# Binarised 3x3 convolution with residual, then a top-k-gated feed-forward layer

A Trainium2 kernel in raw Bass, and a series of changes to it. Each change is traced through the code, then its result is given.

Each image is handled as `NCH` = 7 chunks of `T` = 448 tokens, channels on the 128 partitions. Phase 1 centres the input, takes signs, convolves with signed weights on the Tensor engine and stores the result in f16 while batch statistics are collected. Phase 2 walks `POS` = 56 positions per image: ACT applies batch norm and ReLU into `zr`, Pool adds that to `xb`, and the chunks are then transposed, normalised, routed and sent through the hidden layers. Images alternate between two copies of `xb`, `y16`, `base` and `yo`, and the `pairs` helper runs the steady part as a hardware loop over two images. All order between engines and DMAs comes from explicit semaphores, most of whose counts are computed from image and chunk.

## The inputs

The reference program's inputs, by name, type and shape:

~~~text
x: float32 [32, 128, 56, 56]
L0_conv_w: float32 [128, 128, 3, 3]
L0_conv_b: float32 [128]
L0_conv_gamma: float32 [128]
L0_conv_beta: float32 [128]
L0_ffn_attention_mask: float32 [8, 1, 1, 2048]
L0_ffn_wr: float32 [128, 1]
L0_ffn_br: float32 [1]
L0_ffn_w1: float32 [128, 512]
L0_ffn_b1: float32 [512]
L0_ffn_w2: float32 [512, 128]
L0_ffn_b2: float32 [128]
~~~

## The kernel

This version passes the check below. Parts that the changes do not touch are left out, as marked.

~~~python
import numpy as np
import concourse.bass as bass
from concourse import mybir
from contextlib import ExitStack
C = 128
SIDE = 56
TOK = SIDE * SIDE
ROWS = 8
T = ROWS * SIDE
NCH = TOK // T
TAPS = 9
PAD = SIDE + 2
TILE = 112
NT = TOK // TILE
TPG = T // TILE
HID = 512
NB = HID // C
TOP = max(1, int(0.5 * TOK)) - 1
HALF = (NCH + 1) // 2
CAND = 16
SUB = C // CAND
SLEN = TOK // SUB
ROUNDS = 8
MR_ROWS, MR_COLS = 98, 32
EPS = 1e-5
PIECES = 3
T_SCALE = 1024.0
W_TOP = 2.0 ** 14
K_ID, K_CEN, K_STRI, K_TRIU, K_ONES, K_CAND, K_CIDX, K_MHALF, K_END = (
    0, 128, 256, 384, 416, 544, 560, 561, 561 + NT)
def constants():
    t = np.zeros((C, K_END), np.float32)
    p, q = np.arange(C)[:, None], np.arange(C)[None, :]
    t[:, K_ID:K_ID + C] = p == q
    t[:, K_CEN:K_CEN + C] = (p == q) - 1.0 / C
    t[:, K_CAND:K_CAND + CAND - 1] = p % CAND == q[:, 1:CAND]
    t[:, K_STRI:K_STRI + C] = p < q
    t[:, K_TRIU:K_TRIU + MR_COLS] = p <= q[:, :MR_COLS]
    t[:, K_ONES:K_ONES + C] = 1.0
    t[:, K_CIDX] = np.arange(C) % CAND
    t[:, K_MHALF:K_END] = -0.5
    return t
POS = 2 * NB * NCH
RELU_AT = [9, 14, 18, 22, 37, 39, 45]
TRANSPOSE_AT = [1, 3, 4, 5, 9, 10, 11]
VAR_AT = 14
STAT_AT = 23
NORM_AT = [31, 39, 47, 54, 63, 71, 76]
BASE_AT = [34, 42, 52, 58, 65, 73, 79]
ROUTER_AT = [15, 16, 17, 20, 21, 23, 27]
COUNT_AT = [35, 39, 42, 46, 50, 53, 58, 61]
MASK_AT = 66
SCAN_AT = 69
OUT_AT = [19, 24, 29, 33, 38, 45, 52]
def block_kernel(nc, consts, x_in, cw_in, cb_in, gamma_in, beta_in, wr_in, br_in, w1_in, b1_in,
# ... lines 56 to 58 left out
    ALU = mybir.AluOpType
    ACT = mybir.ActivationFunctionType
    AX = mybir.AxisListType
    x_v = x_in.rearrange("b c h w -> (b c) (h w)")
    out_v = out.rearrange("b c h w -> (b c) (h w)")
    y_dram = nc.dram_tensor("y_int", [n_img * C, TOK], f16).ap()
    w_dram = nc.dram_tensor("w_row", [n_img, TOK], f32).ap()
    with ExitStack() as ctx:
        def sb(name, shape, dt):
            return ctx.enter_context(nc.sbuf_tensor(name, shape, dt))
        def sem(name):
            return ctx.enter_context(nc.semaphore(name))
        kt = sb("kt", [C, K_END], f32)
        ident = kt[:, K_ID:K_ID + C]
        centre_r = sb("centre_r", [C, C], f32r)
        ones_b = sb("ones_b", [C, C], bf16)
# ... lines 75 to 79 left out
        b1c = sb("b1c", [C, NB], f32)
        cols = sb("cols", [C, 8], f32)
        cb_c, gamma_c, beta_c, b2_c, wr_c, br_c = (cols[:, i:i + 1] for i in range(6))
        wsel_h = sb("wsel_h", [C, 2 * C], f16)
        wsel_l = sb("wsel_l", [C, 2 * C], f16)
        wr_s = sb("wr_s", [C, 1], f32)
        norms = sb("norms", [C, 2], f32)
        roots = sb("roots", [C, 2], f32)
        up = sb("up", [C, 2], f32)
        undo = sb("undo", [C, 2], f32)
        sm = sb("sm", [C, 32], f32)
        (bound, abs_sum, bn_ve, bn_r, mean_y, bias_d) = (sm[:, i:i + 1] for i in range(6))
        half = sm[:, 6:8]
        squares = sm[:, 8:10]
        wmean = sm[:, 16:16 + TAPS]
        bn_mv = sm[:, 26:28]
        ident_b = sb("ident_b", [C, C], bf16)
        steps = sb("steps", [C, ROUNDS], f32)
        candc = sb("candc", [C, ROUNDS], f32)
        neg_b = sb("neg_b", [C, 1], f32)
        cand0 = sb("cand0", [C, 1], f32)
        alpha = sb("alpha", [C, 1], f32)
        bn_s = sb("bn_s", [C, 1], f32)
        bn_t = sb("bn_t", [C, 1], f32)
        xb = [sb(f"xb{b}", [C, TOK], f32) for b in range(2)]
        y16 = [sb(f"y16{b}", [C, TOK], f16) for b in range(2)]
        base = [sb(f"base{b}", [C, TOK], f32) for b in range(2)]
        yo = [sb(f"yo{b}", [C, TOK], f32) for b in range(2)]
        th = sb("th", [C, TOK], f16)
        tl = sb("tl", [C, TOK], f16)
        sg = [yo[b][:, 0:PAD * PAD // 2].bitcast(bf16).rearrange("p (r w) -> p r w", w=PAD) for b in range(2)]
        bnst = base[0][:, 0:n_img * NCH * 6].rearrange("p (g s) -> p g s", s=6)
        xh = [sb(f"xh{b}", [C, T], f32r) for b in range(2)]
        xl = [sb(f"xl{b}", [C, T], f32r) for b in range(2)]
        zr = [sb(f"zr{b}", [C, T], f32) for b in range(2)]
        ur = [sb(f"ur{b}", [C, T], f32) for b in range(2)]
        tr = [sb(f"tr{b}", [C, T], f32) for b in range(2)]
        hs = [sb(f"hs{b}", [C, NB, T], f32) for b in range(2)]
        cw, cwc = (o[:, TOK - C * TAPS:TOK] for o in yo)
        cwa = base[1][:, 0:C * TAPS]
        cws = base[1][:, C * TAPS:C * TAPS * 3 // 2].bitcast(bf16).rearrange("o (t i) -> o t i", i=C)
        w1_f = base[1][:, 2 * C * TAPS:2 * C * TAPS + HID]
        rows = sb("rows", [C, TOK], bf16)
# ... lines 123 to 140 left out
        ps = ctx.enter_context(nc.psum_tensor("ps", [C, 8, 512], f32))
        H_BANK, Y_BANK, T_BANK, BC0, BC1 = 0, 4, 5, 6, 7
        CEN_BANK, CONV_BANK = 0, 2
# ... lines 144 to 150 left out
        prep = sem("prep")
        prep_pool = sem("prep_pool")
        squares_ready = sem("squares_ready")
        squares_summed = sem("squares_summed")
        bound_ready = sem("bound_ready")
        bound_rooted = sem("bound_rooted")
        cw_centred = sem("cw_centred")
        abs_summed = sem("abs_summed")
        cw_signed = sem("cw_signed")
        cw_transposed = sem("cw_transposed")
        tables_ready = sem("tables_ready")
        var_bn_ready = sem("var_bn_ready")
        bn_rooted = sem("bn_rooted")
        cw_ready = sem("cw_ready")
        border_clear = sem("border_clear")
        x_in_s = [sem(f"x_in{b}") for b in range(2)]
        xh_ready = sem("xh_ready")
        split_ready = sem("split_ready")
        centred = sem("centred")
        signed = sem("signed")
        conv_done = sem("conv_done")
        y_copied = sem("y_copied")
        bn_taken = sem("bn_taken")
        y_saved = [sem(f"y_saved{b}") for b in range(2)]
        coef_ready = sem("coef_ready")
        xy_in = [[sem(f"xy_in{b}_{part}") for part in range(2)] for b in range(2)]
        relu_ready = sem("relu_ready")
        x1_ready = sem("x1_ready")
        transposed = sem("transposed")
        stats_taken = sem("stats_taken")
        stat_step = sem("stat_step")
        var_ready = sem("var_ready")
        rstd_ready = sem("rstd_ready")
        mr_ready = sem("mr_ready")
        stat_rows = sem("stat_rows")
        rms_h = sem("rms_h")
        rms_ready = sem("rms_ready")
        norm_rows_in = sem("norm_rows_in")
        bc_stats = sem("bc_stats")
        u_ready = sem("u_ready")
        t_ready = sem("t_ready")
        base_ready = sem("base_ready")
        th_ready = sem("th_ready")
        tl_ready = sem("tl_ready")
        w_done = sem("w_done")
        w_taken = sem("w_taken")
        w_saved = sem("w_saved")
        w_search_in = sem("w_search_in")
        w_mask_in = sem("w_mask_in")
        part_counts = sem("part_counts")
        counts_summed = sem("counts_summed")
        search_step = sem("search_step")
        mask_step = sem("mask_step")
        ties_ready = sem("ties_ready")
        ties_t = sem("ties_t")
        ties_copied = sem("ties_copied")
        ties_scanned = sem("ties_scanned")
        gate_ready = sem("gate_ready")
        gate_rows_in = sem("gate_rows_in")
        bc_gate = sem("bc_gate")
        h_done = sem("h_done")
        h_ready = sem("h_ready")
        y_done = sem("y_done")
        y_taken = sem("y_taken")
        gated = sem("gated")
        out_ready = sem("out_ready")
        out_saved = [sem(f"out_saved{b}") for b in range(2)]
        def wait_count(eng, semaphore, value):
            if not (isinstance(value, int) and value <= 0):
                eng.wait_ge(semaphore, value)
        def pairs(eng, body, first, last, lo, hi):
            for n in range(lo, first):
                body(n, n % 2)
            turns = (last - first) // 2
            with eng.Fori(0, turns) as k:
                body(k * 2 + first, first % 2)
                body(k * 2 + (first + 1), (first + 1) % 2)
            for n in range(first + 2 * turns, hi):
                body(n, n % 2)
        def is_int(n):
            return isinstance(n, int)
        def has(n, low=0, high=n_img):
            return not is_int(n) or low <= n < high
        def cut(t, c, size=T):
            return t[:, c * size:(c + 1) * size]
        LOW_PART_AT = [p + 1 for p in NORM_AT]
        def due(table, shift, n, b, pos):
            steps = [table] if is_int(table) else table
            found = []
            for at, m, mb in ((pos, n + shift, (b + shift) % 2), (pos + POS, n + shift - 1, (b + shift + 1) % 2)):
                if at in steps and has(m):
                    found.append((m, mb, steps.index(at)))
            return found
        def done(table, shift, n, pos):
            steps = [table] if is_int(table) else table
            if is_int(n):
                return sum((m - shift) * POS + p < n * POS + pos for m in range(n_img) for p in steps)
            return (n + shift) * len(steps) + (sum(p < pos for p in steps) - sum(p - POS >= pos for p in steps))
        MASK_STEPS = 9
        PART = (slice(0, HALF * T), slice(HALF * T, TOK))
# ... lines 251 to 254 left out
        def _(sp):
            sp.dma_start(cw, cw_in.rearrange("o i h w -> o (i h w)")).then_inc(cw_loaded, 16)
            sp.dma_start(xb[0][:, 0:HALF * T], x_v[0:C, 0:HALF * T]).then_inc(x0_begun, 16)
            sp.dma_start(xb[0][:, HALF * T:TOK], x_v[0:C, HALF * T:TOK]).then_inc(x_in_s[0], 16)
            sp.dma_start(xb[1][:, :], x_v[C:2 * C, :]).then_inc(x_in_s[1], 16)
            sp.dma_start(w1_f, w1_in).then_inc(params_in, 16)
            sp.dma_start(w2_c[:, :, :], w2_in.rearrange("(n p) d -> p n d", p=C)).then_inc(params_in, 16)
# ... lines 262 to 268 left out
            def load_x(n, b, part):
                sp.dma_start(xb[b][:, PART[part]], x_v[bass.ds(n * C, C), PART[part]]).then_inc(xy_in[b][part], 16)
            def load_y(n, b, part):
                sp.dma_start(y16[b][:, PART[part]], y_dram[bass.ds(n * C, C), PART[part]]
                             ).then_inc(xy_in[b][part], 16)
            def phase1(n, b):
                sp.wait_ge(split_ready, (n + 1) * NCH)
                if has(n + 2):
                    sp.dma_start(xb[b][:, :], x_v[bass.ds((n + 2) * C, C), :]).then_inc(x_in_s[b], 16)
                else:
                    for part in range(2):
                        load_x(n + 2 - n_img, b, part)
                sp.wait_ge(y_copied, (n + 1) * NCH)
                sp.dma_start(y_dram[bass.ds(n * C, C), :], y16[b][:, :]).then_inc(y_saved[b], 16)
# ... lines 283 to 288 left out
            def store(n, b, part):
                sp.wait_ge(out_ready, n * NCH + (HALF, NCH)[part])
                sp.dma_start(out_v[bass.ds(n * C, C), PART[part]], yo[b][:, PART[part]]).then_inc(out_saved[b], 16)
# ... lines 292 to 309 left out
                    sp.dma_start(w_dram[bass.ds(n, 1), :].rearrange("a (c t) -> (a c) t", t=T),
                                 wrow[:, :]).then_inc(w_saved, 16)
                    sp.wait_ge(w_saved, (n + 1) * 16)
                    w_n = w_dram[bass.ds(n, 1), :]
                    sp.dma_start(wse[:, :], w_n.rearrange("a (s t) -> s a t", s=SUB).to_broadcast([SUB, CAND, SLEN])
                                 ).then_inc(w_search_in, 16)
                    sp.dma_start(wk[:, :], w_n.rearrange("a (r t) -> (a r) t", t=MR_COLS)).then_inc(w_mask_in, 16)
                if has(n + 2, 2):
                    sp.wait_ge(base_ready, (n + 1) * NCH)
                    load_x(n + 2, b, 1)
                    load_y(n + 2, b, 1)
                if has(n - 1):
                    store(n - 1, 1 - b, 0)
                    store(n - 1, 1 - b, 1)
            pairs(sp, phase2, *P2, -2, n_img + 1)
            for b in range(2):
                sp.wait_ge(out_saved[b], 32 * (n_img // 2))
        @block.gpsimd
        def _(pool):
            for b in range(2):
                nc.gpsimd.memset(sg[b], 0.0).then_inc(border_clear, 1)
            nc.gpsimd.memset(wsel_h[:, :], 0.0).then_inc(prep_pool, 1)
            nc.gpsimd.memset(wsel_l[:, :], 0.0).then_inc(prep_pool, 1)
            pool.wait_ge(bound_ready, 1)
            nc.gpsimd.tensor_tensor(roots[:, :], norms[:, :], half, ALU.pow).then_inc(bound_rooted, 1)
            pool.wait_ge(var_bn_ready, 1)
            nc.gpsimd.tensor_tensor(bn_r, bn_ve, kt[:, K_MHALF:K_MHALF + 1], ALU.pow).then_inc(bn_rooted, 1)
            def residual(n, b, c):
                pool.wait_ge(relu_ready, n * NCH + c + 1)
                nc.gpsimd.tensor_tensor(cut(xb[b], c), cut(xb[b], c), zr[(b + c) % 2][:, :],
                                        ALU.add).then_inc(x1_ready, 1)
            def low_part(n, b, c):
                pool.wait_ge(th_ready, n * NCH + c + 1)
                nc.gpsimd.tensor_tensor(cut(tl, c), tr[(b + c) % 2][:, :], cut(th, c),
                                        ALU.subtract).then_inc(tl_ready, 1)
            def add_base(m, b, c):
                g = m * NCH + c
                pool.wait_ge(gated, g + 1)
                pool.wait_ge(base_ready, g + 1)
                nc.gpsimd.tensor_tensor(cut(yo[b], c), cut(yo[b], c), cut(base[b], c),
                                        ALU.add).then_inc(out_ready, 1)
            def phase2(n, b):
                for pos in range(POS):
                    for m, mb, _ in due(VAR_AT + 1, 1, n, b, pos):
                        pool.wait_ge(var_ready, m + 1)
                        nc.gpsimd.tensor_tensor(rm[:, 0, :], stw[:, 5, :], kt[0:TILE, K_MHALF:K_END],
                                                ALU.pow).then_inc(rstd_ready, 1)
                    for m, mb, c in due(RELU_AT, 2, n, b, pos):
                        residual(m, mb, c)
                    for m, mb, c in due(LOW_PART_AT, 1, n, b, pos):
                        if has(m - 1):
                            pool.wait_ge(h_done, ((m - 1) * NCH + c + 1) * NB)
                            pool.wait_ge(w_done, m)
                        low_part(m, mb, c)
                    for m, mb, c in due([p + 1 for p in OUT_AT], -1, n, b, pos):
                        add_base(m, mb, c)
            pairs(pool, phase2, *P2, -2, n_img + 1)
        @block.scalar
        def _(act):
            act.dma_start(kt[:, :], consts).then_inc(kt_loaded, 16)
            act.wait_ge(cw_centred, 1)
            nc.scalar.activation(cwa, cwc, ACT.Abs, accum_out=abs_sum).then_inc(abs_summed, 1)
            nc.scalar.activation(cws, cwc.rearrange("o (i t) -> o t i", t=TAPS),
                                 ACT.Sign).then_inc(cw_signed, 1)
            for t in range(TAPS):
                act.wait_ge(cw_transposed, t + 1)
                nc.scalar.activation(cwT[:, t, :], ps[:, t % 2, 0:C // 2].bitcast(bf16),
                                     ACT.Copy).then_inc(cw_ready, 1)
            def sign(n, b, c):
                g = n * NCH + c
                act.wait_ge(centred, g + 1)
                if c == 0:
                    if has(n - 2):
                        act.wait_ge(conv_done, (n - 1) * NCH)
                    if is_int(n) and n < 2:
                        act.wait_ge(border_clear, n + 1)
                bank = CEN_BANK + (b + c) % 2
                nc.scalar.activation(sg[b][:, 1 + c * ROWS:1 + (c + 1) * ROWS, 1:1 + SIDE],
                                     ps[:, bank, 0:T].rearrange("p (r w) -> p r w", w=SIDE),
                                     ACT.Sign).then_inc(signed, 1)
            for c in range(NCH):
                sign(0, 0, c)
            def phase1(n, b):
                for c in range(NCH):
                    act.wait_ge(conv_done, n * NCH + c + 1)
                    if c == 0 and has(n - 2):
                        act.wait_ge(y_saved[b], (n - b) * 8)
                        act.wait_ge(bn_taken, (n - 1) * NCH)
                    nc.scalar.activation(cut(y16[b], c), ps[:, CONV_BANK + (b + c) % 2, 0:T],
                                         ACT.Copy).then_inc(y_copied, 1)
                    if has(n + 1):
                        sign(n + 1, 1 - b, c)
            pairs(act, phase1, 3, n_img - 1, 0, n_img)
            act.wait_ge(coef_ready, 2)
            def phase2(n, b):
                for pos in range(POS):
                    slot, j = divmod(pos, 2 * NB)
                    if j < NB and has(n):
                        g = n * NCH + slot
                        act.wait_ge(h_done, g * NB + j + 1)
                        if j == 0:
                            wait_count(act, y_done, g - 1)
                        nc.scalar.activation(hs[(b + slot) % 2][:, j, :], ps[:, H_BANK + j, 0:T],
                                             ACT.Gelu_apprx_tanh, bias=b1c[:, j:j + 1],
                                             scale=undo[:, 1:2]).then_inc(h_ready, 1)
                    if j == 2 * NB - 1 and (has(n) and slot > 0 or slot == 0 and has(n - 1)):
                        c = (slot - 1) % NCH
                        m, mb = (n, b) if slot > 0 else (n - 1, 1 - b)
                        act.wait_ge(y_done, m * NCH + c + 1)
                        if c == 0 and has(m - 2):
                            act.wait_ge(out_saved[mb], (m - mb) * 16)
                        nc.scalar.activation(cut(yo[mb], c), ps[:, Y_BANK, 0:T], ACT.Identity,
                                             bias=b2_c).then_inc(y_taken, 1)
                    for m, mb, c in due(RELU_AT, 2, n, b, pos):
                        if c in (0, HALF):
                            act.wait_ge(xy_in[mb][c // HALF], (m - mb) * 16 + 32)
                        wait_count(act, x1_ready, m * NCH + c - 1)
                        nc.scalar.activation(zr[(mb + c) % 2][:, :], cut(y16[mb], c), ACT.Relu,
                                             bias=bn_t[:, :], scale=bn_s[:, :]).then_inc(relu_ready, 1)
                    for m, mb, c in due(LOW_PART_AT, 1, n, b, pos):
                        if has(m - 1):
                            act.wait_ge(h_done, ((m - 1) * NCH + c + 1) * NB)
                            act.wait_ge(w_done, m)
                        act.wait_ge(t_ready, m * NCH + c + 1)
                        nc.scalar.activation(cut(th, c), tr[(mb + c) % 2][:, :], ACT.Copy).then_inc(th_ready, 1)
            pairs(act, phase2, *P2, -2, n_img + 1)
        @block.vector
        def _(dve):
            done = [0]
            def link(ins):
                done[0] += 1
                ins.then_inc(prep, 1)
                dve.wait_ge(prep, done[0])
            V = nc.vector
            dve.wait_ge(kt_loaded, 16)
            V.tensor_copy(ident_b[:, :], ident).then_inc(tables_ready, 1)
            V.tensor_copy(centre_r[:, :], kt[:, K_CEN:K_CEN + C]).then_inc(tables_ready, 1)
            def split(n, b, c):
                g = n * NCH + c
                if is_int(n) and n == 0:
                    if c in (0, HALF):
                        dve.wait_ge(x_in_s[0] if c else x0_begun, 16)
                elif c == 0:
                    dve.wait_ge(x_in_s[b], (n - b) * 8 + 16)
                wait_count(dve, centred, g - 1)
                V.tensor_copy(xh[(b + c) % 2][:, :], cut(xb[b], c)).then_inc(xh_ready, 1)
            def split_low(n, b, c):
                dve.wait_ge(xh_ready, n * NCH + c + 1)
                V.tensor_tensor(xl[(b + c) % 2][:, :], cut(xb[b], c), xh[(b + c) % 2][:, :].bitcast(f32),
                                ALU.subtract).then_inc(split_ready, 1)
            dve.wait_ge(cw_loaded, 16)
            link(V.tensor_reduce(wmean, cw.rearrange("o (i t) -> o t i", t=TAPS), AX.X, ALU.add))
            link(V.tensor_scalar(wmean, wmean, 1.0 / C, None, ALU.mult))
            cw3 = cw.rearrange("o (i t) -> o i t", t=TAPS)
# ... lines 464 to 471 left out
            def batch_stats(n, b, c):
                g = n * NCH + c
                dve.wait_ge(y_copied, g + 1)
                V.bn_stats(bnst[:, bass.ds(g, 1), :], cut(y16[b], c)).then_inc(bn_taken, 1)
            def phase1(n, b):
                for c in range(NCH):
                    if has(n + 1):
                        split(n + 1, 1 - b, c)
                        split_low(n + 1, 1 - b, c)
                    if c:
                        batch_stats(n, b, c - 1)
                    elif has(n - 1):
                        batch_stats(n - 1, 1 - b, NCH - 1)
            phase1(0, 0)
            dve.wait_ge(params_in, 16 * N_PARAMS)
            V.tensor_copy(cand_sel[:, :], kt[:, K_CAND:K_CAND + CAND - 1])
            V.tensor_copy(ones_b[:, :], kt[:, K_ONES:K_ONES + C])
            V.memset(half, 0.5)
            V.tensor_tensor(squares[:, 0:1], wr_c, wr_c, ALU.mult)
            link(V.tensor_tensor(w1_s[:, :], w1_f, w1_f, ALU.mult))
            V.tensor_reduce(squares[:, 1:2], w1_s[:, :], AX.X, ALU.add).then_inc(squares_ready, 1)
            phase1(1, 1)
            dve.wait_ge(squares_summed, 1)
            link(V.tensor_scalar(norms[:, :], ps[:, BC0, 0:2], float(C), 1e-30, ALU.mult, ALU.add))
            V.tensor_scalar(norms[:, 1:2], norms[:, 1:2], 1.0 / C, None, ALU.mult).then_inc(bound_ready, 1)
            phase1(2, 0)
# ... lines 498 to 504 left out
            link(V.tensor_scalar(wr_s[:, :], wr_c, up[:, 0:1], None, ALU.mult))
            dve.wait_ge(prep_pool, 2)
            V.tensor_copy(w1_h[:, :], w1_s[:, :])
            link(V.tensor_copy(wsel_h[:, C:C + 1], wr_s[:, :]))
# ... lines 509 to 526 left out
            link(V.tensor_scalar(bn_ve, bn_mv[:, 1:2], alpha[:, :], alpha[:, :], ALU.mult, ALU.mult))
            V.tensor_scalar(bn_ve, bn_ve, EPS, None, ALU.add).then_inc(var_bn_ready, 1)
            link(V.tensor_tensor(bias_d, cb_c, mean_y, ALU.subtract))
            dve.wait_ge(bn_rooted, 1)
            link(V.tensor_tensor(bn_r, bn_r, gamma_c, ALU.mult))
            V.tensor_tensor(bn_s[:, :], bn_r, alpha[:, :], ALU.mult).then_inc(coef_ready, 1)
            V.scalar_tensor_tensor(bn_t[:, :], bias_d, bn_r, beta_c, ALU.mult, ALU.add).then_inc(coef_ready, 1)
            def tile_stats(m, c):
                dve.wait_ge(transposed, m * NCH + c + 1)
                for i in range(TPG):
                    last = V.bn_stats(st[:, c * TPG + i, :], ps[0:TILE, BC0 + c % 2, i * C:(i + 1) * C])
                last.then_inc(stats_taken, 1)
            STAT_STEPS = 6
            mean2, dif, m2sum, sq, var_c, ve_c = (stw[:, i, :] for i in range(6))
            def link_stat(ins, m, j):
                ins.then_inc(stat_step, 1)
                dve.wait_ge(stat_step, m * STAT_STEPS + j)
            def token_variance(m):
                dve.wait_ge(stats_taken, (m + 1) * NCH)
                V.tensor_tensor(mean2, st[:, :, 1], st[:, :, 4], ALU.add)
                link_stat(V.tensor_tensor(dif, st[:, :, 1], st[:, :, 4], ALU.subtract), m, 1)
                V.tensor_tensor(m2sum, st[:, :, 2], st[:, :, 5], ALU.add)
                link_stat(V.tensor_tensor(sq, dif, dif, ALU.mult), m, 2)
                link_stat(V.scalar_tensor_tensor(var_c, sq, C / 4.0, m2sum, ALU.mult, ALU.add), m, 3)
                V.tensor_scalar(ve_c, var_c, 1.0 / C / T_SCALE ** 2, EPS / T_SCALE ** 2, ALU.mult,
                                ALU.add).then_inc(var_ready, 1)
            def mean_over_std(m):
                dve.wait_ge(rstd_ready, m + 1)
                V.scalar_tensor_tensor(rm[:, 1, :], mean2, 0.5, rm[:, 0, :], ALU.mult, ALU.mult).then_inc(mr_ready, 1)
            def split_stats(m):
                dve.wait_ge(stat_rows, m + 1)
                src = ps[0:NT, BC0, 0:2 * C].rearrange("j (q p) -> j q p", q=2)[:, :, 0:TILE]
                link_stat(V.tensor_copy(rms[:, 0, :, :], src), m, 4)
                link_stat(V.tensor_tensor(rrest[:, :, :], src, rms[:, 0, :, :], ALU.subtract), m, 5)
                link_stat(V.tensor_copy(rms[:, 1, :, :], rrest[:, :, :]), m, 6)
                V.tensor_tensor(rms[:, 2, :, :], rrest[:, :, :], rms[:, 1, :, :], ALU.subtract).then_inc(rms_ready, 1)
            def scale_tokens(m, b, c):
                g = m * NCH + c
                ring = (b + c) % 2
                dve.wait_ge(bc_stats, 2 * g + 1)
                V.tensor_tensor(ur[ring][:, :], cut(xb[b], c), ps[:, BC0, 0:T], ALU.mult).then_inc(u_ready, 1)
            def centre_tokens(m, b, c):
                g = m * NCH + c
                ring = (b + c) % 2
                dve.wait_ge(bc_stats, 2 * g + 2)
                dve.wait_ge(u_ready, g + 1)
                wait_count(dve, th_ready, g - 1)
                wait_count(dve, tl_ready, g - 1)
                V.tensor_tensor(tr[ring][:, :], ur[ring][:, :], ps[:, BC1, 0:T], ALU.subtract).then_inc(t_ready, 1)
            def token_base(m, b, c):
                g = m * NCH + c
                ring = (b + c) % 2
                dve.wait_ge(t_ready, g + 1)
                if has(m - 2):
                    dve.wait_ge(out_ready, (m - 2) * NCH + c + 1)
                V.scalar_tensor_tensor(cut(base[b], c), tr[ring][:, :], 1.0 / T_SCALE, cut(xb[b], c), ALU.mult,
                                       ALU.add).then_inc(base_ready, 1)
            def take_router(n):
                dve.wait_ge(w_done, n + 1)
                if has(n - 1):
                    dve.wait_ge(w_saved, n * 16)
                V.tensor_scalar(wrow[:, :], ps[0:NCH, T_BANK, 0:T], undo[0:NCH, 0:1], br_c[0:NCH, :],
                                ALU.mult, ALU.add).then_inc(w_taken, 1)
            SEARCH_STEPS = 3 * ROUNDS - 1
            def count_above(n, r):
                if r == 0:
                    dve.wait_ge(w_search_in, (n + 1) * 16)
                else:
                    dve.wait_ge(search_step, n * SEARCH_STEPS + 3 * r)
                with nc.allow_low_precision(reason="integers up to SLEN"):
                    V.tensor_scalar(junk[:, :], wse[:, :], cand0[:, :] if r == 0 else cand_c, None, ALU.is_ge,
                                    ALU.add, accum_out=cnt_c[:, :]).then_inc(part_counts, 1)
            def choose(n, r):
                dve.wait_ge(counts_summed, n * ROUNDS + r + 1)
                V.tensor_scalar(reached[:, :], cnt_ps, float(TOP), None, ALU.is_ge, ALU.add,
                                accum_out=idx_c).then_inc(search_step, 1)
            def raise_end(n, r):
                dve.wait_ge(search_step, n * SEARCH_STEPS + 3 * r + 1)
                V.tensor_scalar(lo_c, idx_c, steps[:, r:r + 1], neg_b[:, :] if r == 0 else lo_c,
                                ALU.mult, ALU.add).then_inc(search_step, 1)
            def next_candidate(n, r):
                dve.wait_ge(search_step, n * SEARCH_STEPS + 3 * r + 2)
                if r + 1 < ROUNDS:
                    V.tensor_scalar(cand_c, lo_c, candc[:, r + 1:r + 2], None, ALU.add).then_inc(search_step, 1)
            above, at_least, ties, keep, chosen, gate = (mk[:, i, :] for i in range(6))
            R = slice(0, MR_ROWS)
            def link_mask(ins, n, j):
                ins.then_inc(mask_step, 1)
                dve.wait_ge(mask_step, n * MASK_STEPS + j)
            def find_ties(n):
                dve.wait_ge(w_mask_in, (n + 1) * 16)
                V.tensor_scalar(at_least, wk[:, :], lo_c[R, :], 0.0, ALU.subtract, ALU.is_ge)
                link_mask(V.tensor_scalar(above, wk[:, :], lo_c[R, :], steps[R, ROUNDS - 1:ROUNDS],
                                          ALU.subtract, ALU.is_ge), n, 1)
                link_mask(V.tensor_tensor(ties, at_least, above, ALU.subtract), n, 2)
                V.tensor_reduce(rowg_c[R, :], above, AX.X, ALU.add)
                V.tensor_reduce(rowe_c[R, :], ties, AX.X, ALU.add).then_inc(ties_ready, 1)
            def copy_ties(n):
                dve.wait_ge(ties_t, n + 1)
                V.tensor_copy(et[:, :], ps[0:MR_COLS, T_BANK, 0:MR_ROWS])
                V.tensor_copy(off_c[R, :], off_ps).then_inc(ties_copied, 1)
            def gates(n):
                dve.wait_ge(ties_scanned, n + 1)
                dve.wait_ge(ties_copied, n + 1)
                link_mask(V.tensor_scalar(keep, ps[R, T_BANK, C:C + MR_COLS], off_c[R, :], float(TOP),
                                          ALU.add, ALU.is_le), n, 3)
                link_mask(V.tensor_tensor(keep, keep, ties, ALU.mult), n, 4)
                link_mask(V.tensor_tensor(chosen, above, keep, ALU.add), n, 5)
                link_mask(V.tensor_tensor(gate, chosen, wk[:, :], ALU.mult), n, 6)
                link_mask(V.tensor_copy(mks[:, 0, :], gate), n, 7)
                link_mask(V.tensor_tensor(grest[:, :], gate, mks[:, 0, :], ALU.subtract), n, 8)
                link_mask(V.tensor_copy(mks[:, 1, :], grest[:, :]), n, 9)
                V.tensor_tensor(mks[:, 2, :], grest[:, :], mks[:, 1, :], ALU.subtract).then_inc(gate_ready, 1)
            def apply_gate(m, b, c):
                g = m * NCH + c
                dve.wait_ge(bc_gate, g + 1)
                dve.wait_ge(y_taken, g + 1)
                V.tensor_tensor(cut(yo[b], c), cut(yo[b], c), ps[:, BC1, 0:T], ALU.mult).then_inc(gated, 1)
            def phase2(n, b):
                for pos in range(POS):
# ... lines 647 to 678 left out
                    for m, mb, r in rounds:
                        if r + 1 < ROUNDS:
                            count_above(m, r + 1)
                        else:
                            find_ties(m)
            pairs(dve, phase2, *P2, -1, n_img + 1)
        @block.tensor
        def _(pe):
            M = nc.tensor.matmul
# ... lines 688 to 694 left out
            def centre(n, b, c):
                g = n * NCH + c
                pe.wait_ge(split_ready, g + 1)
                wait_count(pe, signed, g - 1)
                bank = ps[:, CEN_BANK + (b + c) % 2, 0:T]
                M(bank, centre_r[:, :], xh[(b + c) % 2][:, :], start=True, stop=False)
                M(bank, centre_r[:, :], xl[(b + c) % 2][:, :], start=False, stop=True).then_inc(centred, 1)
            def conv(n, b, c):
                g = n * NCH + c
                pe.wait_ge(signed, n * NCH + min(c + 2, NCH))
                wait_count(pe, y_copied, g - 1)
                bank = ps[:, CONV_BANK + (b + c) % 2, 0:T].rearrange("p (r w) -> p r w", w=SIDE)
                for t in range(TAPS):
                    dy, dx = divmod(t, 3)
                    last = M(bank, cwT[:, t, :], sg[b][:, c * ROWS + dy:c * ROWS + dy + ROWS, dx:dx + SIDE],
                             start=t == 0, stop=t == TAPS - 1)
                last.then_inc(conv_done, 1)
            for c in range(NCH):
                centre(0, 0, c)
            def phase1(n, b):
                for c in range(NCH):
                    conv(n, b, c)
                    if has(n + 1):
                        centre(n + 1, 1 - b, c)
            phase1(0, 0)
            pe.wait_ge(squares_ready, 1)
            M(ps[:, BC0, 0:2], kt[:, K_ONES:K_ONES + C], squares, start=True, stop=True).then_inc(squares_summed, 1)
            pairs(pe, phase1, *P1, 1, n_img)
            pe.wait_ge(y_copied, n_img * NCH)
            pe.wait_ge(bn_taken, n_img * NCH)
            def transposes(m, b, c, n, pos):
                pe.wait_ge(x1_ready, m * NCH + c + 1)
                wait_count(pe, t_ready if c % 2 else u_ready, done(NORM_AT, 1, n, pos))
                if c % 2:
                    wait_count(pe, gated, done(OUT_AT, -1, n, pos))
                if c > 1:
                    pe.wait_ge(stats_taken, m * NCH + c - 1)
                for i in range(TPG):
                    lo = c * T + i * TILE
                    last = nc.tensor.transpose(ps[0:TILE, BC0 + c % 2, i * C:(i + 1) * C], xb[b][:, lo:lo + TILE], ident)
                last.then_inc(transposed, 1)
            def router(n, b, c):
                pe.wait_ge(tl_ready, n * NCH + c + 1)
                if c == 0 and has(n - 1):
                    pe.wait_ge(mask_step, (n - 1) * MASK_STEPS + 3)
                bank = ps[:, T_BANK, 0:T]
                for i, (w, t) in enumerate(((wsel_h, th), (wsel_h, tl), (wsel_l, th))):
                    last = M(bank, w[:, C - c:2 * C - c], cut(t, c), start=c == 0 and i == 0,
                             stop=c == NCH - 1 and i == 2)
                if c == NCH - 1:
                    last.then_inc(w_done, 1)
            def rows_of_stats(m, n, pos):
                pe.wait_ge(mr_ready, m + 1)
                wait_count(pe, u_ready, done(NORM_AT, 1, n, pos))
                for q in range(2):
                    last = nc.tensor.transpose(ps[0:NT, BC0, q * C:q * C + TILE], rm[:, q, :],
                                               ident[0:TILE, 0:TILE])
                last.then_inc(stat_rows, 1)
            def spread_stats(m, b, c, n, pos):
                g = m * NCH + c
                if c == 0:
                    pe.wait_ge(norm_rows_in, (m + 1) * 2 * PIECES * 16)
                wait_count(pe, u_ready, g)
                wait_count(pe, stats_taken, done(TRANSPOSE_AT, 1, n, pos + 1))
                wait_count(pe, rms_ready, done(STAT_AT, 1, n, pos + 1))
                M(ps[:, BC0, 0:T], ones_b[0:PIECES, :], cut(rows[0:PIECES, :], c), start=True, stop=True).then_inc(bc_stats, 1)
                wait_count(pe, t_ready, g)
                wait_count(pe, gated, done(OUT_AT, -1, n, pos + 1))
                M(ps[:, BC1, 0:T], ones_b[32:32 + PIECES, :], cut(rows[32:32 + PIECES, :], c), start=True, stop=True).then_inc(bc_stats, 1)
            def spread_gates(m, b, c, n, pos):
                g = m * NCH + c
                if c == 0:
                    pe.wait_ge(gate_rows_in, (m + 1) * PIECES * 16)
                wait_count(pe, gated, g)
                wait_count(pe, t_ready, done(NORM_AT, 1, n, pos))
                wait_count(pe, stats_taken, done(TRANSPOSE_AT, 1, n, pos + 1))
                M(ps[:, BC1, 0:T], ones_b[64:64 + PIECES, :], cut(rows[64:64 + PIECES, :], c), start=True, stop=True).then_inc(bc_gate, 1)
            def hidden(n, b, c, j):
                g = n * NCH + c
                if j == 0:
                    pe.wait_ge(tl_ready, g + 1)
                wait_count(pe, h_ready, (g - 1) * NB + j + 1)
                bank = ps[:, H_BANK + j, 0:T]
                blk = slice(j * C, (j + 1) * C)
                M(bank, w1_h[:, blk], cut(th, c), start=True, stop=False)
                M(bank, w1_h[:, blk], cut(tl, c), start=False, stop=False)
                M(bank, w1_l[:, blk], cut(th, c), start=False, stop=True).then_inc(h_done, 1)
            def output(n, b, c, j):
                g = n * NCH + c
                if j == 0:
                    wait_count(pe, y_taken, g)
                first, final = j == 0, j == NB - 1
                bank = ps[:, Y_BANK, 0:T]
                pe.wait_ge(h_ready, g * NB + j + 1)
                last = M(bank, w2_c[:, j, :], hs[(b + c) % 2][:, j, :], start=first, stop=final)
                if j == NB - 1:
                    last.then_inc(y_done, 1)
            def sum_counts(n, r):
                pe.wait_ge(part_counts, n * ROUNDS + r + 1)
                if r == 0:
                    pe.wait_ge(w_taken, n + 1)
                M(cnt_ps, cnt_c[:, :].to_broadcast([C, C]), cand_sel[:, :], start=True,
                  stop=True).then_inc(counts_summed, 1)
            def transpose_ties(n):
                pe.wait_ge(ties_ready, n + 1)
                R = slice(0, MR_ROWS)
                nc.tensor.transpose(ps[0:MR_COLS, T_BANK, 0:MR_ROWS], ties_sb, ident[R, R])
                M(off_ps, kt[R, K_ONES:K_ONES + MR_ROWS], rowg_c[R, :], start=True, stop=False)
                M(off_ps, kt[R, K_STRI:K_STRI + MR_ROWS], rowe_c[R, :], start=False, stop=True).then_inc(ties_t, 1)
            def scan_ties(n):
                pe.wait_ge(ties_copied, n + 1)
                M(ps[0:MR_ROWS, T_BANK, C:C + MR_COLS], et[:, :], kt[0:MR_COLS, K_TRIU:K_TRIU + MR_COLS],
                  start=True, stop=True).then_inc(ties_scanned, 1)
# ... lines 808 to 834 left out
N_PARAMS = 12
_INS = ["x", "L0_conv_w", "L0_conv_b", "L0_conv_gamma", "L0_conv_beta", "L0_ffn_wr", "L0_ffn_br",
        "L0_ffn_w1", "L0_ffn_b1", "L0_ffn_w2", "L0_ffn_b2"]
def kernel(**inputs):
# ... lines 839 to 844 left out
    args = [nc.dram_tensor(name, a.shape, mybir.dt.from_np(a.dtype), kind="ExternalInput").ap()
            for name, a in arrays.items()]
    shape = arrays["x"].shape
    args.append(nc.dram_tensor("result", shape, mybir.dt.float32, kind="ExternalOutput").ap())
# ... lines 849 to 852 left out
~~~

## The check

Each version is built for the chip and then run in the instruction-level simulator with its race detector on. The run must end, and the outputs must be finite and agree with the reference within bounds. A version can fail by a data race (a PSUM bank conflict among them), a semaphore race, a deadlock, NaN or inf, wrong values, a read of memory that it has not written, or a refusal by the build. The simulator fills memory that was never written with NaN and refuses most reads of bytes that still belong to an earlier tile.

## Change 1, to the kernel above

~~~diff
--- before.py
+++ after.py
@@ -98,6 +98,7 @@
         candc = sb("candc", [C, ROUNDS], f32)
         neg_b = sb("neg_b", [C, 1], f32)
         cand0 = sb("cand0", [C, 1], f32)
+        gap = sb("gap", [1, 1], f32)
         alpha = sb("alpha", [C, 1], f32)
         bn_s = sb("bn_s", [C, 1], f32)
         bn_t = sb("bn_t", [C, 1], f32)
@@ -175,7 +176,8 @@
         coef_ready = sem("coef_ready")
         xy_in = [[sem(f"xy_in{b}_{part}") for part in range(2)] for b in range(2)]
         relu_ready = sem("relu_ready")
-        x1_ready = sem("x1_ready")
+        x1_ready = [sem(f"x1_ready{i}") for i in range(2)]
+        gap_passed = sem("gap_passed")
         transposed = sem("transposed")
         stats_taken = sem("stats_taken")
         stat_step = sem("stat_step")
@@ -218,6 +220,9 @@
         def wait_count(eng, semaphore, value):
             if not (isinstance(value, int) and value <= 0):
                 eng.wait_ge(semaphore, value)
+        def await_x1(eng, n, b, c):
+            wait_count(eng, x1_ready[(b + c) % 2], ((n - b) * NCH // 2 + (b * NCH + c) // 2 + 1) * 16
+                       if is_int(n) else (n - b) * NCH * 8 + ((b * NCH + c) // 2 + 1) * 16)
         def pairs(eng, body, first, last, lo, hi):
             for n in range(lo, first):
                 body(n, n % 2)
@@ -328,6 +333,7 @@
         def _(pool):
             for b in range(2):
                 nc.gpsimd.memset(sg[b], 0.0).then_inc(border_clear, 1)
+            nc.gpsimd.memset(gap[:, :], 0.0)
             nc.gpsimd.memset(wsel_h[:, :], 0.0).then_inc(prep_pool, 1)
             nc.gpsimd.memset(wsel_l[:, :], 0.0).then_inc(prep_pool, 1)
             pool.wait_ge(bound_ready, 1)
@@ -336,8 +342,10 @@
             nc.gpsimd.tensor_tensor(bn_r, bn_ve, kt[:, K_MHALF:K_MHALF + 1], ALU.pow).then_inc(bn_rooted, 1)
             def residual(n, b, c):
                 pool.wait_ge(relu_ready, n * NCH + c + 1)
-                nc.gpsimd.tensor_tensor(cut(xb[b], c), cut(xb[b], c), zr[(b + c) % 2][:, :],
-                                        ALU.add).then_inc(x1_ready, 1)
+                wait_count(pool, gap_passed, n * NCH + c)
+                nc.gpsimd.tensor_tensor(gap[:, :], kt[0:1, 0:1], kt[0:1, 0:1], ALU.add).then_inc(gap_passed, 1)
+                nc.gpsimd.dma_start(cut(xb[b], c), zr[(b + c) % 2][:, :],
+                                    accum_op=ALU.add).then_inc(x1_ready[(b + c) % 2], 16)
             def low_part(n, b, c):
                 pool.wait_ge(th_ready, n * NCH + c + 1)
                 nc.gpsimd.tensor_tensor(cut(tl, c), tr[(b + c) % 2][:, :], cut(th, c),
@@ -423,7 +431,7 @@
                     for m, mb, c in due(RELU_AT, 2, n, b, pos):
                         if c in (0, HALF):
                             act.wait_ge(xy_in[mb][c // HALF], (m - mb) * 16 + 32)
-                        wait_count(act, x1_ready, m * NCH + c - 1)
+                        await_x1(act, m, mb, c - 2)
                         nc.scalar.activation(zr[(mb + c) % 2][:, :], cut(y16[mb], c), ACT.Relu,
                                              bias=bn_t[:, :], scale=bn_s[:, :]).then_inc(relu_ready, 1)
                     for m, mb, c in due(LOW_PART_AT, 1, n, b, pos):
@@ -723,7 +731,7 @@
             pe.wait_ge(y_copied, n_img * NCH)
             pe.wait_ge(bn_taken, n_img * NCH)
             def transposes(m, b, c, n, pos):
-                pe.wait_ge(x1_ready, m * NCH + c + 1)
+                await_x1(pe, m, b, c)
                 wait_count(pe, t_ready if c % 2 else u_ready, done(NORM_AT, 1, n, pos))
                 if c % 2:
                     wait_count(pe, gated, done(OUT_AT, -1, n, pos))
~~~

The change replaces the residual add in `residual` with an accumulating DMA from `zr` into `xb`, preceded by a small add into `gap`, and splits `x1_ready` into two semaphores by chunk parity. Two things are to be checked: whether each `await_x1` count is reached only when the DMA for that chunk has landed, and whether every write to `gap` is ordered after the one before it.

Number the chunks g = `n * NCH + c`. `NCH` is 7 and `b` is the parity of `n`, so `(b + c) % 2` is the parity of g. Each DMA adds 16 to its parity's semaphore, and `await_x1` waits for 16 * (g // 2 + 1): for g = 9 that is 80, the sum of chunks 1, 3, 5, 7 and 9. Before ACT writes `zr` for g it runs `await_x1(act, m, mb, c - 2)`, and Pool issues DMA g only after `relu_ready` reaches g + 1. DMA g - 2 has therefore landed before DMA g starts. One DMA at most is in flight per semaphore, so a full count means that this chunk has landed.

The add for g waits for `gap_passed` to reach g, which takes all g earlier adds. For g = 0 there is no count. The `memset` precedes the `bn_rooted` power on Pool's queue, DVE waits for `bn_rooted` before `coef_ready`, and ACT waits for `coef_ready` before any `relu_ready`. Every write to `gap` is ordered, and the add reads only `kt`.

Verdict: it passes the check.

Result: the version passed the check.

## Change 2, on top of change 1

~~~diff
--- before.py
+++ after.py
@@ -342,8 +342,7 @@
             nc.gpsimd.tensor_tensor(bn_r, bn_ve, kt[:, K_MHALF:K_MHALF + 1], ALU.pow).then_inc(bn_rooted, 1)
             def residual(n, b, c):
                 pool.wait_ge(relu_ready, n * NCH + c + 1)
-                wait_count(pool, gap_passed, n * NCH + c)
-                nc.gpsimd.tensor_tensor(gap[:, :], kt[0:1, 0:1], kt[0:1, 0:1], ALU.add).then_inc(gap_passed, 1)
+                nc.gpsimd.tensor_tensor(gap[:, :], gap[:, :], gap[:, :], ALU.add)
                 nc.gpsimd.dma_start(cut(xb[b], c), zr[(b + c) % 2][:, :],
                                     accum_op=ALU.add).then_inc(x1_ready[(b + c) % 2], 16)
             def low_part(n, b, c):
~~~

The change makes the small add in `residual` read and write `gap` itself, and removes its wait on `gap_passed` and its increment. Two things are to be checked: whether each add on `gap` is ordered after the earlier write of `gap` that it reads, the `memset` included, and whether no remaining wait needs a count from `gap_passed`.

The `memset` of `gap` stands on Pool's queue ahead of the power that raises `bn_rooted`. DVE waits for that before raising `coef_ready`, ACT waits for `coef_ready` to reach 2 before its ReLUs, and the first add waits for `relu_ready` at 1. The `memset` is ordered before the first add.

The add for image 0, chunk 1 reads the `gap` that chunk 0's add wrote, and its only wait is `relu_ready` at 2. ACT's ReLU for chunk 1 calls `await_x1` with `c - 2` = -1, whose count is (0 - 1 + 1) * 16 = 0, so it waits for nothing from Pool's residual step. Both ReLUs can finish before chunk 0's add does.

The sole wait on `gap_passed` leaves together with its sole increment, so no count is missing. On a chip one Q7 core serves partition 0 for both adds and takes them in turn (the Trainium skill, "GPSIMD Engine Reference"), so the hazard between different cores that the page describes is absent, but the simulator's race detector still asks for a wait. The second add's read of `gap` races with the first add's write.

Verdict: it fails with a data race.

Result: the version failed with a data race.

~~~text
RaceCondition: Single-core race (core 0)
READ(gap) without proper synchronization with prior op WRITE(gap) which is Pool instruction #13, but this READ is only synchronized with Pool instructions through #12.
Prior Instruction I-454 :  PL TensorTensor wait:S[relu_ready]>=1 out=[dt.float32@gap_set:[[1, 1], [1, 1]]] in=[dt.float32@gap_set:[[1, 1], [1, 1]], dt.float32@gap_set:[[1, 1], [1, 1]]] op=AluOpType.add 
Current Instruction I-457 :  PL TensorTensor wait:S[relu_ready]>=2 out=[dt.float32@gap_set:[[1, 1], [1, 1]]] in=[dt.float32@gap_set:[[1, 1], [1, 1]], dt.float32@gap_set:[[1, 1], [1, 1]]] op=AluOpType.add 
~~~

## Change 3, on top of change 1

~~~diff
--- before.py
+++ after.py
@@ -333,7 +333,6 @@
         def _(pool):
             for b in range(2):
                 nc.gpsimd.memset(sg[b], 0.0).then_inc(border_clear, 1)
-            nc.gpsimd.memset(gap[:, :], 0.0)
             nc.gpsimd.memset(wsel_h[:, :], 0.0).then_inc(prep_pool, 1)
             nc.gpsimd.memset(wsel_l[:, :], 0.0).then_inc(prep_pool, 1)
             pool.wait_ge(bound_ready, 1)
@@ -341,9 +340,8 @@
             pool.wait_ge(var_bn_ready, 1)
             nc.gpsimd.tensor_tensor(bn_r, bn_ve, kt[:, K_MHALF:K_MHALF + 1], ALU.pow).then_inc(bn_rooted, 1)
             def residual(n, b, c):
+                pool.wait_ge(prep_pool, 2)
                 pool.wait_ge(relu_ready, n * NCH + c + 1)
-                wait_count(pool, gap_passed, n * NCH + c)
-                nc.gpsimd.tensor_tensor(gap[:, :], kt[0:1, 0:1], kt[0:1, 0:1], ALU.add).then_inc(gap_passed, 1)
                 nc.gpsimd.dma_start(cut(xb[b], c), zr[(b + c) % 2][:, :],
                                     accum_op=ALU.add).then_inc(x1_ready[(b + c) % 2], 16)
             def low_part(n, b, c):
~~~

The change removes the `memset` of `gap` and the small add with its `gap_passed` wait, and puts a wait on `prep_pool` at the head of `residual`. Two things are to be checked: whether `relu_ready` alone orders each accumulating DMA after the write of `zr` and the load of `xb`, and whether successive DMAs without an instruction between them share neither bytes nor an ambiguous `x1_ready` count.

The activation that writes `zr` carries the increment of `relu_ready`, and `residual` waits for `n * NCH + c + 1`, which includes that chunk. Before the ReLUs of chunks 0 and 4, ACT waits on `xy_in[mb][c // HALF]` for `(m - mb) * 16 + 32`: 32 for each image of that buffer, 16 from the `x` part and 16 from the `y` part. Part 0 covers chunks 0 to 3 and part 1 chunks 4 to 6, so `relu_ready` also stands after the load of `xb`. The added wait for `prep_pool` at 2 is met by the two `wsel` memsets earlier on the same queue.

Chunks g and g + 1 use different columns of `xb`, or the other `xb`, and differ in parity, hence in `zr` buffer and in `x1_ready` semaphore. Chunks g and g + 2 share both, but ACT waits for chunk g first: for g + 2 = 7 it waits for (5 // 2 + 1) * 16 = 48, the total of chunks 1, 3 and 5. Neighbouring DMAs share no bytes, and each semaphore has one DMA in flight. `residual` no longer names `gap`.

Verdict: it passes the check.

Result: the version passed the check.
